# Expert phase: place of the last half-width chunk, and the division of the closing layer-norm and residual work among Pool, Vector and the sync queue

A Trainium2 kernel in raw Bass, reviewed for correctness before it was run.

## The reference

~~~python
import numpy as np
import jax
import jax.numpy as jnp
def _softmax(x, axis=-1):
    return jax.nn.softmax(x, axis=axis)
def _gelu(x):
    return jax.nn.gelu(x, approximate=True)
def _silu(x):
    return jax.nn.silu(x)
def _sigmoid(x):
    return jax.nn.sigmoid(x)
def _layernorm(x, axis=-1, eps=1e-05):
    m = jnp.mean(x, axis=axis, keepdims=True)
    v = jnp.var(x, axis=axis, keepdims=True)
    return (x - m) / jnp.sqrt(v + eps)
def _scatter_add(tgt, idx, src, axis=0):
    return tgt.at[idx].add(src)
def _segment_sum(src, seg, n):
    return jax.ops.segment_sum(src, seg, n)
kernel_name = 'mk_sandwich_d1_jaxref_r4_922294'
def setup_inputs(seed: int=0):
    np.random.seed(seed)
    _w = jnp.asarray
    def _L0_attn_setup():
        import jax, jax.numpy as jnp
        import numpy as np
        IMG_SIZE = 224
        PATCH_SIZE = 16
        CONTEXT_LEN = 79
        LATENT_DIM = 256
        NUM_HEADS = 16
        NUM_PATCHES = (IMG_SIZE // PATCH_SIZE) ** 2
        SEQ_LEN = NUM_PATCHES + CONTEXT_LEN
        BATCH = 8
        def prefix_lm_mask(num_img_patches, total):
            m = np.tril(np.ones((total, total), dtype=np.float32))
            m[:num_img_patches, :num_img_patches] = 1.0
            return jnp.asarray(m)
        key = jax.random.key(seed)
        k_x, k_q, k_k, k_v, k_o, k_b = jax.random.split(key, 6)
        d = LATENT_DIM
        scale = 1.0 / np.sqrt(d)
        return {'x': jax.random.normal(k_x, (BATCH, SEQ_LEN, d), dtype=jnp.float32), 'w_q': jax.random.normal(k_q, (d, d), dtype=jnp.float32) * scale, 'w_k': jax.random.normal(k_k, (d, d), dtype=jnp.float32) * scale, 'w_v': jax.random.normal(k_v, (d, d), dtype=jnp.float32) * scale, 'w_o': jax.random.normal(k_o, (d, d), dtype=jnp.float32) * scale, 'b_o': jax.random.normal(k_b, (d,), dtype=jnp.float32) * 0.01}
    _L0_attn_in = _L0_attn_setup()
    def _L0_ffn_setup():
        import jax, jax.numpy as jnp
        import numpy as np
        E = 8
        TOP_K = 2
        ROUTE_SCALE = 1.0
        ALPHA = 1.702
        LIMIT = 7.0
        D = 256
        F = 256
        B, S = (2, 256)
        def swiglu(h):
            g = jnp.minimum(h[..., ::2], LIMIT)
            l = jnp.clip(h[..., 1::2], -LIMIT, LIMIT)
            return g * jax.nn.sigmoid(ALPHA * g) * (l + 1.0)
        if __name__ == '__main__':
            out = reference(**setup_inputs())
            print(out.shape, out.dtype)
        key = jax.random.key(seed)
        ks = jax.random.split(key, 16)
        sd = 1.0 / np.sqrt(D)
        sf = 1.0 / np.sqrt(F)
        return {'x': jax.random.normal(ks[0], (B, S, D), jnp.float32), 'gate_w': jax.random.normal(ks[1], (E, D), jnp.float32) * sd, 'gate_b': jax.random.normal(ks[2], (E,), jnp.float32) * 0.01, 'w1': jax.random.normal(ks[3], (E, 2 * F, D), jnp.float32) * sd, 'b1': jax.random.normal(ks[4], (E, 2 * F), jnp.float32) * 0.01, 'w3': jax.random.normal(ks[5], (E, 2 * F, D), jnp.float32) * sd, 'b3': jax.random.normal(ks[6], (E, 2 * F), jnp.float32) * 0.01, 'w2': jax.random.normal(ks[7], (E, D, F), jnp.float32) * sf, 'b2': jax.random.normal(ks[8], (E, D), jnp.float32) * 0.01, 'sw1': jax.random.normal(ks[9], (2 * F, D), jnp.float32) * sd, 'sb1': jax.random.normal(ks[10], (2 * F,), jnp.float32) * 0.01, 'sw3': jax.random.normal(ks[11], (2 * F, D), jnp.float32) * sd, 'sb3': jax.random.normal(ks[12], (2 * F,), jnp.float32) * 0.01, 'sw2': jax.random.normal(ks[13], (D, F), jnp.float32) * sf, 'sb2': jax.random.normal(ks[14], (D,), jnp.float32) * 0.01}
    _L0_ffn_in = _L0_ffn_setup()
    _d = {'L0_attn_x': _L0_attn_in['x'], 'L0_attn_w_q': _L0_attn_in['w_q'], 'L0_attn_w_k': _L0_attn_in['w_k'], 'L0_attn_w_v': _L0_attn_in['w_v'], 'L0_attn_w_o': _L0_attn_in['w_o'], 'L0_attn_b_o': _L0_attn_in['b_o'], 'L0_ffn_gate_w': _L0_ffn_in['gate_w'], 'L0_ffn_gate_b': _L0_ffn_in['gate_b'], 'L0_ffn_w1': _L0_ffn_in['w1'], 'L0_ffn_b1': _L0_ffn_in['b1'], 'L0_ffn_w3': _L0_ffn_in['w3'], 'L0_ffn_b3': _L0_ffn_in['b3'], 'L0_ffn_w2': _L0_ffn_in['w2'], 'L0_ffn_b2': _L0_ffn_in['b2'], 'L0_ffn_sw1': _L0_ffn_in['sw1'], 'L0_ffn_sb1': _L0_ffn_in['sb1'], 'L0_ffn_sw3': _L0_ffn_in['sw3'], 'L0_ffn_sb3': _L0_ffn_in['sb3'], 'L0_ffn_sw2': _L0_ffn_in['sw2'], 'L0_ffn_sb2': _L0_ffn_in['sb2']}
    _x0 = _d['L0_attn_x']
    _d['L0_attn_x'] = jax.random.normal(jax.random.fold_in(jax.random.key(seed), 1), (4, 2048, 256), dtype=_x0.dtype)
    del _x0
    return _d
def reference(L0_attn_x, L0_attn_w_q, L0_attn_w_k, L0_attn_w_v, L0_attn_w_o, L0_attn_b_o, L0_ffn_gate_w, L0_ffn_gate_b, L0_ffn_w1, L0_ffn_b1, L0_ffn_w3, L0_ffn_b3, L0_ffn_w2, L0_ffn_b2, L0_ffn_sw1, L0_ffn_sb1, L0_ffn_sw3, L0_ffn_sb3, L0_ffn_sw2, L0_ffn_sb2):
    def _L0_attn_ref(x, w_q, w_k, w_v, w_o, b_o):
        import jax, jax.numpy as jnp
        import numpy as np
        IMG_SIZE = 224
        PATCH_SIZE = 16
        CONTEXT_LEN = 79
        LATENT_DIM = 256
        NUM_HEADS = 16
        NUM_PATCHES = (IMG_SIZE // PATCH_SIZE) ** 2
        SEQ_LEN = NUM_PATCHES + CONTEXT_LEN
        BATCH = 8
        def prefix_lm_mask(num_img_patches, total):
            m = np.tril(np.ones((total, total), dtype=np.float32))
            m[:num_img_patches, :num_img_patches] = 1.0
            return jnp.asarray(m)
        B, S, D = x.shape
        H = NUM_HEADS
        hd = D // H
        q = (x @ w_q.T).reshape(B, S, H, hd).transpose(0, 2, 1, 3)
        k = (x @ w_k.T).reshape(B, S, H, hd).transpose(0, 2, 1, 3)
        v = (x @ w_v.T).reshape(B, S, H, hd).transpose(0, 2, 1, 3)
        scores = jnp.einsum('bhqd,bhkd->bhqk', q, k) / jnp.sqrt(jnp.float32(hd))
        mask = prefix_lm_mask(NUM_PATCHES, S)
        scores = jnp.where(mask == 0, jnp.float32(-jnp.inf), scores)
        attn = jax.nn.softmax(scores, axis=-1)
        ctx = jnp.einsum('bhqk,bhkd->bhqd', attn, v)
        ctx = ctx.transpose(0, 2, 1, 3).reshape(B, S, D)
        return ctx @ w_o.T + b_o
    def _L0_ffn_ref(x, gate_w, gate_b, w1, b1, w3, b3, w2, b2, sw1, sb1, sw3, sb3, sw2, sb2):
        import jax, jax.numpy as jnp
        import numpy as np
        E = 8
        TOP_K = 2
        ROUTE_SCALE = 1.0
        ALPHA = 1.702
        LIMIT = 7.0
        D = 256
        F = 256
        B, S = (2, 256)
        def swiglu(h):
            g = jnp.minimum(h[..., ::2], LIMIT)
            l = jnp.clip(h[..., 1::2], -LIMIT, LIMIT)
            return g * jax.nn.sigmoid(ALPHA * g) * (l + 1.0)
        if __name__ == '__main__':
            out = reference(**setup_inputs())
            print(out.shape, out.dtype)
        inp_shape = x.shape
        xt = x.reshape(-1, D)
        logits = xt @ gate_w.T
        scores = jax.nn.softmax(logits.astype(jnp.float32), axis=-1)
        biased = scores + gate_b.astype(jnp.float32)
        idx = jax.lax.top_k(biased, TOP_K)[1]
        weights = (jnp.take_along_axis(scores, idx, axis=-1) * ROUTE_SCALE).astype(x.dtype)
        cw = jnp.sum(jax.nn.one_hot(idx, E, dtype=x.dtype) * weights[..., None], axis=1)
        h1 = jnp.einsum('td,efd->etf', xt, w1) + b1[:, None, :]
        h3 = jnp.einsum('td,efd->etf', xt, w3) + b3[:, None, :]
        a = swiglu(h1 * h3)
        y = jnp.einsum('etf,edf->etd', a, w2) + b2[:, None, :]
        routed = jnp.einsum('te,etd->td', cw, y)
        sh = swiglu((xt @ sw1.T + sb1) * (xt @ sw3.T + sb3))
        shared = sh @ sw2.T + sb2
        return (routed + shared).reshape(inp_shape)
    x = L0_attn_x
    x = x + _layernorm(_L0_attn_ref(_layernorm(x, axis=-1), L0_attn_w_q, L0_attn_w_k, L0_attn_w_v, L0_attn_w_o, L0_attn_b_o), axis=-1)
    x = x + _layernorm(_L0_ffn_ref(_layernorm(x, axis=-1), L0_ffn_gate_w, L0_ffn_gate_b, L0_ffn_w1, L0_ffn_b1, L0_ffn_w3, L0_ffn_b3, L0_ffn_w2, L0_ffn_b2, L0_ffn_sw1, L0_ffn_sb1, L0_ffn_sw3, L0_ffn_sb3, L0_ffn_sw2, L0_ffn_sb2), axis=-1)
    return x
_drawn_inputs = setup_inputs
def setup_inputs(seed=0):
    import zlib
    import numpy as np
    out = dict(_drawn_inputs(seed))
    spreads = {}
    factors = {'L0_ffn_b1': 8.0,
     'L0_ffn_b3': 8.0,
     'L0_ffn_b2': 21.446,
     'L0_ffn_sb1': 8.0,
     'L0_ffn_sb3': 8.0,
     'L0_ffn_sb2': 8.0}
    for name, (base, spread) in spreads.items():
        noise = np.random.default_rng([zlib.crc32(name.encode()), seed]).standard_normal(out[name].shape)
        drawn = base * np.exp(spread * noise) if base else spread * noise
        out[name] = jnp.asarray(drawn.astype(out[name].dtype))
    for name, factor in factors.items():
        out[name] = (out[name] * factor).astype(out[name].dtype)
    return out
~~~

## The kernel before

This version passed the check below.

Parts that the change does not touch are left out, as marked.

~~~python
from contextlib import ExitStack
import numpy as np
import concourse.bass as bass
from concourse import mybir
P = 128
B, SEQ, D = 4, 2048, 256
T = B * SEQ
H, HD = 16, 16
PREFIX = (224 // 16) ** 2
E, F = 8, 256
KT = D // P
CH = 512
TPC = CH // P
NCH = T // CH
BCH = SEQ // CH
NT = T // P
TEAM = 4
TEAMS = H // TEAM
EPS = 1e-5
LIMIT = 7.0
Q_SLOTS = (0, 0, 1)
K_SLOTS = (0, 1, 0)
SROWS = len(Q_SLOTS) * HD
GUARD = 2
KROWS = SROWS + GUARD
STRIP = 64
MASKED = -1.0e38
VA_W = 32
STRIP_W = 32
GREATEST = 3.0e38
ROUTED = 2 * T // CH + E - 1
NEC = NCH + ROUTED
HALF_CH = CH // 2
WIDE = 2 * T // CH
NARROW_AT = (4, 9, 15, 20, 25, 31, 36)
WIDE_ROWS = WIDE * CH
ROW_SPACE = WIDE_ROWS + len(NARROW_AT) * HALF_CH
def narrow(k):
    return k in NARROW_AT
def region(k):
    before = sum(1 for m in NARROW_AT if m < k)
    return WIDE + before if narrow(k) else k - before
def tiles_of(k):
    return TPC // 2 if narrow(k) else TPC
assert len(NARROW_AT) == ROUTED - WIDE
assert (2 * T + E * (HALF_CH - 1)) // HALF_CH * HALF_CH <= ROW_SPACE
FILL_ROWS = ROUTED * CH
TAIL = 1 + E
LINE = 16
RW = D + LINE
FIRST = 14
AFTER = FIRST + ROUTED
RING = 4
W13 = KT * 2 * 2 * F
W2 = KT * D
WM = W13 + W2
FB = 2 * F // P
WROW = WM + 2 * FB + D
F32 = mybir.dt.float32
F32R = mybir.dt.float32r
BF16 = mybir.dt.bfloat16
I32 = mybir.dt.int32
U32 = mybir.dt.uint32
ALU = mybir.AluOpType
ACT = mybir.ActivationFunctionType
AX_X = mybir.AxisListType.X
assert (2 * T + E * (CH - 1)) // CH <= ROUTED
class Phase:
    def __init__(self, nc, ctx, name):
        self.nc, self.ctx, self.name = nc, ctx, name
        self.sems = []
# ... lines 72 to 76 left out
    def sb(self, name, shape, dt=F32):
        return self.ctx.enter_context(self.nc.sbuf_tensor(f"{self.name}_{name}", shape, dt))
    def sb2(self, name, shape, dt=F32):
        return [self.sb(f"{name}{s}", shape, dt) for s in range(2)]
    def ps(self, name, shape):
        return self.ctx.enter_context(self.nc.psum_tensor(f"{self.name}_{name}", shape, F32))
    def sem(self, name):
        self.sems.append(self.nc.alloc_semaphore(f"{self.name}_{name}"))
# ... lines 85 to 118 left out
def build(nc, x, w_attn, w_gate, b_o, gate_b, w_experts, out):
    def dram(name, shape, dt=F32):
        return nc.dram_tensor(name, shape, dt, kind="Internal").ap()
# ... lines 122 to 139 left out
    with ExitStack() as whole:
# ... lines 141 to 149 left out
        slot = keep.sb("slot", [P, 2, NT], I32)
        expert_of = keep.sb("expert_of", [1, NEC], I32)
        first_rows = keep.sb("first_rows", [P, TPC, RW])
        first_weights = keep.sb("first_weights", [P, WROW])
        x_loaded = [keep.sem(f"rows{b}_loaded") for b in range(RING)]
        w_loaded = keep.sem2("weights_loaded")
        with ExitStack() as first_half:
# ... lines 157 to 162 left out
            with ExitStack() as between:
# ... lines 164 to 171 left out
                with nc.psum_tensor("logits", [P, NT, E], F32) as logits:
# ... lines 173 to 210 left out
def project(nc, ident, power, minus_one, heads_of, norms, wqkv, wo, gw, w_attn, w_gate, guard, x_ch, qk_parts, v_scr,
            qk_stored, v_stored):
    with ExitStack() as ctx:
# ... lines 214 to 249 left out
        with nc.Block() as block:
# ... lines 251 to 402 left out
            def _(dve):
                V = nc.vector
                def measure(n, s):
                    dve.wait_ge(x_loaded[s], n * 16 + 16)
                    dve.wait_ge(shift_done[s], n)
# ... lines 408 to 421 left out
                def step(n, s, nxt, prv):
                    if prv is None:
                        measure(0, 0)
                        cut_weights(range(3))
                        lo(0, 0)
                        measure(0, 1)
                        cut_weights(range(3, 4))
                    if prv is not None:
# ... lines 430 to 438 left out
                    if after(n):
                        measure(n + 1, s)
                    dve.wait_ge(v_stored[s], n * 16)
                    dve.wait_ge(v_done[s], n + 1)
# ... lines 443 to 446 left out
SAFE = 40.0
def find_maxima(nc, ident, norms, qk_parts, guard, qk_stored, v_stored, load_queries, load_keys, load_ones,
                load_first_guard):
    with ExitStack() as ctx:
# ... lines 451 to 471 left out
        HEADS = B * H
        QT = SEQ // P
        LOADS = 2 * len(Q_SLOTS)
# ... lines 475 to 485 left out
        with nc.Block() as block:
            @block.vector
            def _(dve):
                V = nc.vector
# ... lines 490 to 531 left out
        with nc.Block() as block:
# ... lines 533 to 567 left out
            def _(dve):
                V = nc.vector
# ... lines 570 to 604 left out
UNITS = list(units())
LAST_UNIT = {c: max(i for i, u in enumerate(UNITS) if u[0] == c) for c in range(BCH)}
HALVES = TEAM // 2
PLACE = 24
SBUFS = 3
PBUFS = 4
VALUES = 2
COPY = VALUES
TURN = VALUES + 1
FINISH = VALUES + 1
NU = len(UNITS)
ALL_TEAMS = B * TEAMS
LATE_UNIT = UNITS.index((BCH - 1, ((1, 0, 0),), 0))
LATE_BEHIND = {13: 0, 14: 1}
LATE_STEPS = {13: 1, 14: 2, 15: 2, 16: 2, 17: 1, 25: 2, 26: 1, 27: 2, 28: 1, 29: 2, 30: 1, 31: 2, 32: 1}
LATE_USED = NU - 3
def late(u):
    return u >= NU and u % NU == LATE_UNIT
RING_UNITS = [u for u in range(ALL_TEAMS * NU) if not late(u)]
RING_OF = {u: r for r, u in enumerate(RING_UNITS)}
HALF_ORDER, VALUE_ORDER = [], []
# ... lines 626 to 634 left out
USED_AT = {u: at + 1 for at, u in enumerate(VALUE_ORDER)}
HALF_AT = {uh: e for e, uh in enumerate(HALF_ORDER)}
EXPED_AT = {uh: at + 1 for at, uh in enumerate(uh for uh in HALF_ORDER if not late(uh[0]))}
VECTOR_AT = {uh: at for at, uh in enumerate(uh for uh in HALF_ORDER if late(uh[0]))}
LOG2E = 1.4426950408889634
LOWEST = -126.0
ROUND = 1.5 * 2.0 ** 23 + 127.0
POWERS = (-0.6931469775972935, 0.2402224208411893, -0.055507337459397184, 0.009671512697276688, -0.001326472638887228)
POLY = 10
def attend(nc, ident, norms, qk_parts, v_scr, guard, qk_stored, v_stored, ctx_ch, rows_in, sums, load_out_first):
    with ExitStack() as ctx:
# ... lines 646 to 657 left out
        FIRST_LOADS = 2 * 2 * len(Q_SLOTS) + 1
        LOADS = 2 * TEAM * len(Q_SLOTS) + 1 + 2
# ... lines 660 to 711 left out
        ZR = 12
        FILLS = FILL_ROWS // (P * ZR)
        assert FILLS * P * ZR == FILL_ROWS and FILLS < ALL_TEAMS and P * ZR % CH == 0
        SR = (T + CH - FIRST * CH) // P // 2
# ... lines 716 to 767 left out
        with nc.Block() as block:
# ... lines 769 to 885 left out
            def _(dve):
                V = nc.vector
# ... lines 888 to 984 left out
def attention_out(nc, ident, power, minus_one, wo, gw, x_ch, ctx_ch, x1_scr, tok_ch, logits,
                  first_cin, bias, first_loaded):
    with ExitStack() as ctx:
# ... lines 988 to 991 left out
        an = ph.sb2("attn", [P, TPC, D])
        x1 = ph.sb2("x1", [P, TPC, D])
        xn = ph.sb2("xn", [P, TPC, D])
        stats = [ph.sb2(f"stats{i}_", [P, TPC, 6]) for i in range(2)]
# ... lines 996 to 1018 left out
        PROJECT, NORM, ADD, TURN_BACK, LOGITS = 1, 2, 3, 4, 5
        STEPS = NCH + LOGITS
        def chunk(c):
            return 0 <= c < NCH
        with nc.Block() as block:
            @block.sync
            def _(sp):
# ... lines 1026 to 1029 left out
                def load_x(c):
                    if c >= 2:
                        sp.wait_ge(x1_done, c - 1)
                    sp.dma_start(xin[c % 2][:], x_ch[c]).then_inc(x_loaded[c % 2], 16)
                def store(c):
                    sp.wait_ge(x1_done, c + 1)
                    sp.dma_start(x1_scr[c], x1[c % 2][:]).then_inc(x1_stored[c % 2], 16)
                    sp.wait_ge(x_normed, (c + 1) * TPC)
                    sp.dma_start(tok_ch[c], xn[c % 2][:]).then_inc(xn_stored[c % 2], 16)
                for k in range(STEPS):
# ... lines 1040 to 1043 left out
                    if chunk(k - ADD):
                        store(k - ADD)
                for s in range(2):
                    sp.wait_ge(x1_stored[s], NCH // 2 * 16)
# ... lines 1048 to 1102 left out
            def _(act):
# ... lines 1104 to 1123 left out
                def second_norm(c):
                    if c >= 2:
                        act.wait_ge(xn_stored[c % 2], c // 2 * 16)
                        act.wait_ge(n_turned, c - 1)
                    norm(1, c, x1, xn, x_normed)
                for k in range(STEPS):
                    if chunk(k - NORM):
# ... lines 1131 to 1138 left out
            def _(dve):
                V = nc.vector
                dve.wait_ge(first_loaded, 2 * 16)
                def context_lo(c):
                    dve.wait_ge(c_hi, c + 1)
                    V.tensor_tensor(ct[c % 2][1][:], psT[:], ct[c % 2][0][:].bitcast(F32), ALU.subtract)\
                        .then_inc(c_lo, 1)
                def measure(i, c, src):
                    n, s = divmod(c, 2)
                    if n:
                        dve.wait_ge(shift_done[i][s], n)
                    stats_of(nc, dve, src, stats[i][s], mv[i][s], n, s, stats_done[i], stats_seen, mv_done[i])
                def add_bias(c):
# ... lines 1152 to 1157 left out
                    dve.wait_ge(biased, 2 * c + 2)
                    measure(0, c, att[c % 2])
                def residual(c):
                    n, s = divmod(c, 2)
                    dve.wait_ge(a_normed, (c + 1) * TPC)
                    dve.wait_ge(x_loaded[s], n * 16 + 16)
                    if n:
                        dve.wait_ge(x1_stored[s], n * 16)
                        dve.wait_ge(x_normed, (c - 1) * TPC)
                    V.tensor_tensor(x1[s][:], an[s][:], xin[s][:], ALU.add).then_inc(x1_done, 1)
                    dve.wait_ge(x1_done, c + 1)
                    measure(1, c, x1[s])
                for k in range(STEPS):
                    if chunk(k - ADD):
# ... lines 1172 to 1176 left out
def route(nc, ident, gate_b, logits, tails, own, slot, expert_of, load_first):
    with ExitStack() as ctx:
# ... lines 1179 to 1215 left out
        past = ph.sb("past", [P, ROUTED, E + 1])
        eidf = ph.sb("eidf", [1, NEC])
        psp = ph.ps("psp", [P, NT, E])
        pst = ph.ps("pst", [P, NT, E])
# ... lines 1220 to 1223 left out
        with nc.Block() as block:
# ... lines 1225 to 1258 left out
            def _(dve):
                V = nc.vector
# ... lines 1261 to 1329 left out
BOTH_STEP = 18
def experts(nc, ident, tok_ch, rows_in, rin_ch, sum_ch, sums, w_experts, tails, own, slot, expert_of, x1_scr, out_ch,
            first_rows, first_raw, x_loaded, w_loaded):
    with ExitStack() as ctx:
# ... lines 1334 to 1346 left out
        TAILS = 4
# ... lines 1348 to 1350 left out
        PAIRS, EARLY = NCH // 2, 4
        PT = 2 * TPC
        HALVED = (3, PAIRS - 1)
        whole = {p: ph.sb(f"acc{p}", [P, 2, TPC, D])[:] for p in range(3)}
        whole.update({4 + i: chunks_in(wraw[i][:], 2) for i in range(2)})
        whole[6] = chunks_in(u[:].rearrange("p f t -> p (f t)"), 2)
        acc = {p: [ap[:, i] for i in range(2)] for p, ap in whole.items()}
        acc[3] = [ring[b][:, :, 0:D] for b in ((AFTER - 2) % RING, (AFTER - 1) % RING)]
        acc[PAIRS - 1] = [chunks_in(half[:].rearrange("p k t -> p (k t)"), 1)[:, 0] for half in (gs, a)]
        early_x1 = [ph.sb(f"x1_{i}", [P, 2, TPC, D])[:] for i in range(EARLY)]
        x1 = [[x[:, i] for i in range(2)] for x in early_x1] + [
            [chunks_in(part[s][h][:].bitcast(F32).rearrange("p k t -> p (k t)"), 1)[:, 0] for h in range(2)]
            for part in (xt, ah) for s in range(2)]
        stats = ph.sb2("stats", [P, PT, 6])
        mv = ph.sb2("mv", [P, PT, 2])
        std, rstd, shift = (ph.sb2(n, [P, PT]) for n in ("std", "rstd", "shift"))
        root = ph.sb2("root", [P, 3, PT])
        eps = ph.sb("eps", [P, 1])
        eps_made = ph.sem("eps_made")
        STEPS = 3
# ... lines 1371 to 1380 left out
        a_hi, a_lo = ph.sem2("a_hi"), ph.sem2("a_lo")
        y_done, y_biased, y_stored = ph.sem2("y_product"), ph.sem2("y_biased"), ph.sem2("y_stored")
        scattered = [ph.sem(f"rows{b}_scattered") for b in range(RING)]
        added, y_weighed = ph.sem2("results_added"), ph.sem2("y_weighed")
        padded, tailed, picked_done = ph.sem("rows_padded"), ph.sem("tails_added"), ph.sem("weights_picked")
        wgt_done, token_done = ph.sem("weights_ready"), ph.sem("tokens_ready")
        acc_loaded, x1_loaded = ([ph.sem(f"{n}{i}") for i in range(PAIRS)] for n in ("sums_loaded", "x1_loaded"))
        stored = ph.sem("out_stored")
        stats_done, mv_done = ph.sem("stats_done"), ph.sem("mv_done")
        std_done, step_done, rstd_done = ph.sem("std_done"), ph.sem("root_steps"), ph.sem("rstd_done")
        shift_done, normed, y_added = ph.sem("shift_done"), ph.sem("normed"), ph.sem("y_added")
        first_done, second_done = ph.sem("first_chunks_ready"), ph.sem("second_chunks_ready")
        HALF = FIRST // 2
        assert FIRST % 2 == 0 and (NCH - FIRST) % 2 == 0 and NCH - FIRST == 2 and PAIRS == 2 * EARLY
        loads = [c for c in range(NEC) if c < 2 or FIRST <= c < AFTER + 2]
        def new_weights(c):
            return c in loads
# ... lines 1398 to 1416 left out
        SCATTERS = 2 * TPC * NCH
        LEAD = 2 * TPC
# ... lines 1419 to 1423 left out
        with nc.Block() as block:
            @block.gpsimd
            def _(pool):
# ... lines 1427 to 1433 left out
                        .then_inc(tailed, 1)
                    pool.wait_ge(tailed, i + 1)
                    for r in range(2):
                        for j in range(TPC):
                            t = i * TPC + j
                            follow_products(pool, (i * 2 + r) * TPC + j)
                            pool.indirect_dma_start(
                                out=rows_in, out_offset=bass.IndirectOffsetOnAxis(slot[:, r, t:t + 1], 0),
                                in_=ring[b][:, j, :], in_offset=None).then_inc(scattered[b], 16)
                def read_tokens(c):
                    b, n = rows_of(c)
                    pool.wait_ge(x_loaded[b], n * 16)
                    held = tiles_in(c)
                    nc.gpsimd.tensor_copy(token[(c - FIRST) % TAILS][:, 0:held], ring[b][:, 0:held, D])\
                        .then_inc(token_done, 1)
                def add(c):
                    n, s = divmod(c, 2)
                    k = c - FIRST
                    pool.wait_ge(y_weighed[s], routed_tiles(c))
                    for m, d in (divmod(c - 1, 2), divmod(c - 2, 2)):
                        wait_kept(pool, m + 1, d)
                    pool.wait_ge(token_done, k + 1)
                    for j in range(tiles_in(c)):
                        pool.indirect_dma_start(
                            out=sums, out_offset=bass.IndirectOffsetOnAxis(token[k % TAILS][:, j:j + 1], 0),
                            in_=y[s][:, j, :], in_offset=None, compute_op=ALU.add).then_inc(added[s], 16)
                read_tokens(FIRST)
                read_tokens(FIRST + 1)
                for c in range(FIRST, AFTER):
                    if c + 2 < AFTER:
                        read_tokens(c + 2)
                    add(c)
                for m, d in (divmod(AFTER - 1, 2), divmod(AFTER - 2, 2)):
                    wait_kept(pool, m + 1, d)
                last = PAIRS - 1
                for p in range(PAIRS):
                    if p == last - 1:
                        pool.wait_ge(acc_loaded[last], 2 * 16)
                        for i in range(2):
                            c = NEC - 2 + i
                            pool.wait_ge(y_biased[c % 2], c // 2 * 2 + 2)
                            nc.gpsimd.tensor_tensor(acc[last][i], acc[last][i], y[c % 2][:], ALU.add)\
                                .then_inc(y_added, 1)
                    pool.wait_ge(x1_loaded[p], 16 * (1 if p < EARLY else 2))
                    pool.wait_ge(normed, p * PT + TPC)
                    nc.gpsimd.tensor_tensor(acc[p][0], acc[p][0], x1[p][0], ALU.add).then_inc(first_done, 1)
                    pool.wait_ge(normed, (p + 1) * PT)
                    nc.gpsimd.tensor_tensor(acc[p][1], acc[p][1], x1[p][1], ALU.add).then_inc(second_done, 1)
            @block.sync
            def _(sp):
                each = 2 * TPC * 16
                def load_tokens(i):
                    n, b = divmod(i, RING)
                    if i >= RING:
                        sp.wait_ge(turned[i % 2], (i - RING) // 2 + 1)
                        sp.wait_ge(scattered[b], n * each)
                    sp.dma_start(ring[b][:, :, 0:D], tok_ch[i]).then_inc(x_loaded[b], 16)
                def load_early_x1(p):
                    sp.dma_start(runs(early_x1[p]), pair_of(x1_scr, p)).then_inc(x1_loaded[p], 16)
                def load_x1(p):
                    for i in range(2):
                        sp.dma_start(x1[p][i], x1_scr[2 * p + i]).then_inc(x1_loaded[p], 16)
                def load_sums(p):
                    if p not in HALVED:
                        sp.dma_start(runs(whole[p]), pair_of(sum_ch, p)).then_inc(acc_loaded[p], 16)
                        return
                    for i in range(2):
                        sp.dma_start(acc[p][i], sum_ch[2 * p + i]).then_inc(acc_loaded[p], 16)
                def store(p):
                    sp.wait_ge(first_done, p + 1)
                    sp.wait_ge(second_done, p + 1)
                    if p not in HALVED:
                        sp.dma_start(pair_of(out_ch, p), runs(whole[p])).then_inc(stored, 16)
                        return
                    for i in range(2):
                        sp.dma_start(out_ch[2 * p + i], acc[p][i]).then_inc(stored, 16)
                for c in range(NEC):
                    s, k = c % 2, c - FIRST
                    if c < FIRST:
                        if c:
                            load_tokens(c)
                        if c == FIRST - 1:
                            for i in range(FIRST, NCH):
                                load_tokens(i)
                    else:
                        b, _ = rows_of(c)
                        sp.wait_ge(turned[s], (c - RING) // 2 + 1)
                        if k == 0:
                            for d in range(RING):
                                sp.wait_ge(scattered[d], NCH // RING * each)
                        if k >= RING:
                            sp.wait_ge(token_done, min(k - RING + 1, ROUTED))
                            sp.wait_ge(wgt_done, min(k - RING + 1, ROUTED))
                        if c < AFTER:
                            sp.dma_start(ring[b][:, 0:tiles_in(c)], rin_ch[k]).then_inc(x_loaded[b], 16)
                        else:
                            sp.dma_start(ring[b][:, :, 0:D], tok_ch[c - ROUTED]).then_inc(x_loaded[b], 16)
                    if c and new_weights(c):
                        sp.wait_ge(w_lo[s], (loads_to(c) - 1) * 2)
                        sp.wait_ge(w_bias[s], loads_to(c) - 1)
                        e = E
                        if FIRST <= c < AFTER:
                            e = sp.value_load(expert_of[0:1, NCH + region(k):NCH + region(k) + 1], min_val=0, max_val=E)
                        sp.dma_start(wraw[s][:], w_experts[bass.ds(e, 1)].rearrange("a p w -> (a p) w"))\
                            .then_inc(w_loaded[s], 16)
                    if FIRST + 4 <= c < FIRST + 4 + EARLY:
                        load_early_x1(c - FIRST - 4)
                for d in range(2):
                    sp.wait_ge(added[d], routed_tiles(AFTER - 2 + (AFTER + d) % 2) * 16)
                for p in range(EARLY):
                    load_sums(p)
                for d in range(2):
                    sp.wait_ge(w_lo[d], 2 * len([c for c in loads if c % 2 == d]))
                    sp.wait_ge(w_bias[d], len([c for c in loads if c % 2 == d]))
                    load_sums(EARLY + d)
                for c in (NEC - 2, NEC - 1):
                    sp.wait_ge(y_done[c % 2], c // 2 * 2 + 2)
                for p in range(EARLY, PAIRS):
                    if p >= EARLY + 2:
                        load_sums(p)
                    load_x1(p)
                    if p >= EARLY + 1:
                        store(p - EARLY - 1)
                for p in range(PAIRS - EARLY - 1, PAIRS):
                    store(p)
                sp.wait_ge(stored, (PAIRS + len(HALVED)) * 16)
            @block.tensor
            def _(pe):
                def turn(n, s):
                    b, loaded = rows_of(2 * n + s)
                    pe.wait_ge(x_loaded[b], loaded * 16)
                    if s == 1:
                        pe.wait_ge(x_lo[0], n + 1)
                    else:
                        pe.wait_ge(x_lo[1], n)
                    transposes(nc, psT, ring[b][:, :, 0:D], ident, tiles_in(2 * n + s)).then_inc(turned[s], 1)
                def hidden(n, s, blocks):
                    cols = tiles_in(2 * n + s) * P
                    pe.wait_ge(x_lo[s], n + 1)
                    pe.wait_ge(w_lo[s], loads_to(2 * n + s) * 2 - 1)
                    for f in blocks:
                        for which, psum, ready in ((1, ps3, p3), (0, ps1, p1)):
                            reader = h3_done if which else u_done
                            if f >= 2:
                                pe.wait_ge(reader[s], n * FB + f - 1)
                            elif s == 1:
                                pe.wait_ge(reader[0], n * FB + f + 3)
                            else:
                                pe.wait_ge(reader[1], n * FB)
                            i = 0
                            for k in range(KT):
                                for aa, bb in PARTS3:
                                    last = nc.tensor.matmul(psum[f % 2][:, 0:cols], wk(w[s][aa], which, k)[:, f * P:(f + 1) * P],
                                                            xt[s][bb][:, k, 0:cols], start=(i == 0), stop=(i == 5))
                                    i += 1
                            last.then_inc(ready[s], 1)
                def down(n, s):
                    pe.wait_ge(a_lo[s], n + 1)
                    pe.wait_ge(w_lo[s], loads_to(2 * n + s) * 2)
                    w2s = [w[s][i][:, W13:WM].rearrange("p (k d) -> p k d", k=KT) for i in range(2)]
                    for t in range(2):
                        if s == 1:
                            pe.wait_ge(y_biased[0], n * 2 + t + 1)
                        else:
                            pe.wait_ge(y_biased[1], n * 2)
                        each = tiles_in(2 * n + s) // 2
                        for v in range(each):
# ... lines 1601 to 1603 left out
                def step(n, s, nxt, prv):
# ... lines 1605 to 1612 left out
                    if nxt is None:
                        down(n, s)
                in_turn(NEC, step)
            @block.scalar
            def _(act):
# ... lines 1618 to 1627 left out
                def second_weights(n, s):
# ... lines 1629 to 1631 left out
                    nc.scalar.activation(w[s][0][:, W13:], wraw[s][:, W13:WM], ACT.Copy).then_inc(w_hi[s], 1)
                    act.wait_ge(y_biased[s], n * 2)
                    nc.scalar.activation(wb[s][:], wraw[s][:, WM:], ACT.Copy).then_inc(w_bias[s], 1)
                def roots(p):
                    act.wait_ge(mv_done, (p + 1) * PT)
                    if p >= 2:
                        act.wait_ge(step_done, (p - 1) * STEPS)
                    nc.scalar.activation(std[p % 2][:], mv[p % 2][:, :, 1], ACT.Sqrt, bias=eps[:]).then_inc(std_done, 1)
                def norm(p, halves):
                    act.wait_ge(shift_done, p + 1)
                    for i in halves:
                        for j in range(TPC):
                            at = i * TPC + j
                            nc.scalar.activation(acc[p][i][:, j], acc[p][i][:, j], ACT.Identity,
                                                 bias=shift[p % 2][:, at:at + 1], scale=rstd[p % 2][:, at:at + 1])\
                                .then_inc(normed, 1)
                def step(n, s, nxt, prv):
                    c = 2 * n + s
# ... lines 1650 to 1674 left out
                    if prv is not None:
                        store(*prv)
                    act.wait_ge(a_done[s], n + 1)
                    act.wait_ge(y_done[s], n * 2)
                    nc.scalar.activation(ah[s][0][:, :, 0:cols], a[:, :, 0:cols], ACT.Copy).then_inc(a_hi[s], 1)
                def store(n, s):
                    c = 2 * n + s
                    if c >= AFTER:
                        return
                    act.wait_ge(y_biased[s], n * 2 + 2)
                    if c < FIRST:
                        act.dma_start(sum_ch[c], y[s][:]).then_inc(y_stored[s], 16)
                        return
                    act.wait_ge(wgt_done, c - FIRST + 1)
                    for j in range(tiles_in(c)):
                        nc.scalar.activation(y[s][:, j], y[s][:, j], ACT.Copy,
                                             scale=wgt[(c - FIRST) % TAILS][:, j:j + 1]).then_inc(y_weighed[s], 1)
                in_turn(NEC, step)
                act.wait_ge(eps_made, 1)
                roots(0)
                for p in range(PAIRS):
                    norm(p, range(1))
                    if p + 1 < PAIRS:
                        roots(p + 1)
                    norm(p, range(1, 2))
# ... lines 1700 to 1702 left out
            def _(dve):
                V = nc.vector
# ... lines 1705 to 1709 left out
                    V.tensor_tensor(w[s][1][:, 0:W13], wraw[s][:, 0:W13], w[s][0][:, 0:W13].bitcast(F32),
                                    ALU.subtract).then_inc(w_lo[s], 1)
                def rows(n, s):
                    dve.wait_ge(x_hi[s], n + 1)
                    cols = tiles_in(2 * n + s) * P
                    V.tensor_tensor(xt[s][1][:, :, 0:cols], psT[:, :, 0:cols], xt[s][0][:, :, 0:cols].bitcast(F32),
                                    ALU.subtract).then_inc(x_lo[s], 1)
                def second_weights(n, s):
                    if not new_weights(2 * n + s):
                        return
                    dve.wait_ge(w_hi[s], loads_to(2 * n + s) * 2)
                    V.tensor_tensor(w[s][1][:, W13:], wraw[s][:, W13:WM], w[s][0][:, W13:].bitcast(F32),
                                    ALU.subtract).then_inc(w_lo[s], 1)
                def result(n, s):
                    c = 2 * n + s
                    k, b = c - FIRST, c % RING
                    routed = FIRST <= c < AFTER
                    held = tiles_in(c)
                    each = held // 2
                    wait_kept(dve, n, s)
                    if routed:
                        if k >= 2:
                            dve.wait_ge(wgt_done, k - 1)
                        V.tensor_tensor(picked[s][:, 0:held], ring[b][:, 0:held, D + 1:D + 1 + E],
                                        bcast(own[:, region(k)], 1, [P, held, E]), ALU.mult).then_inc(picked_done, 1)
                    for t in range(2):
                        dve.wait_ge(y_done[s], n * 2 + t + 1)
                        V.tensor_tensor(y[s][:, each * t:each * t + each], psY[t][:, 0:each],
                                        bcast(wb[s][:, 2 * FB:], 1, [P, each, D]), ALU.add)\
                            .then_inc(y_biased[s], 1)
                        if routed and t == 0:
                            dve.wait_ge(picked_done, k + 1)
                            V.tensor_reduce(wgt[k % TAILS][:, 0:held], picked[s][:, 0:held], AX_X, ALU.add).then_inc(wgt_done, 1)
                def measure_rows(p, i):
                    dve.wait_ge(acc_loaded[p], 2 * 16 if p in HALVED else 16)
                    if p == PAIRS - 1:
                        dve.wait_ge(y_added, i + 1)
                    if p >= 2:
                        dve.wait_ge(mv_done, (p - 1) * PT)
                    for j in range(TPC):
                        V.bn_stats(stats[p % 2][:, i * TPC + j], acc[p][i][:, j]).then_inc(stats_done, 1)
                def measure_end(p):
                    dve.wait_ge(stats_done, (p + 1) * PT)
                    if p >= 2:
                        dve.wait_ge(shift_done, p - 1)
                        dve.wait_ge(std_done, p - 1)
                    for j in range(PT):
                        V.bn_aggr(mv[p % 2][:, j], stats[p % 2][:, j]).then_inc(mv_done, 1)
                def measure(p):
                    measure_rows(p, 0)
                    measure_rows(p, 1)
                    measure_end(p)
                def invert(p):
                    r = root[p % 2]
                    dve.wait_ge(std_done, p + 1)
                    if p >= 2:
                        dve.wait_ge(rstd_done, p - 1)
                    V.reciprocal(r[:, 0], std[p % 2][:]).then_inc(step_done, 1)
                    dve.wait_ge(step_done, p * STEPS + 1)
                    V.scalar_tensor_tensor(r[:, 1], r[:, 0], -0.5, r[:, 0], ALU.mult, ALU.mult).then_inc(step_done, 1)
                    dve.wait_ge(step_done, p * STEPS + 2)
                    V.scalar_tensor_tensor(r[:, 2], mv[p % 2][:, :, 1], EPS, r[:, 1], ALU.add, ALU.mult)\
                        .then_inc(step_done, 1)
                    dve.wait_ge(step_done, p * STEPS + 3)
                    if p >= 2:
                        dve.wait_ge(normed, (p - 1) * PT)
                    V.scalar_tensor_tensor(rstd[p % 2][:], r[:, 2], 1.5, r[:, 0], ALU.add, ALU.mult).then_inc(rstd_done, 1)
                    dve.wait_ge(rstd_done, p + 1)
                    V.scalar_tensor_tensor(shift[p % 2][:], mv[p % 2][:, :, 0], -1.0, rstd[p % 2][:],
                                           ALU.mult, ALU.mult).then_inc(shift_done, 1)
                def step(n, s, nxt, prv):
                    c = 2 * n + s
                    cols = tiles_in(c) * P
                    if prv is None:
                        first_weights(0, 0)
                        rows(0, 0)
                        second_weights(0, 0)
                    dve.wait_ge(w_bias[s], loads_to(c))
                    for f in range(FB):
                        dve.wait_ge(h3_done[s], n * FB + f + 1)
                        dve.wait_ge(p1[s], n * FB + f + 1)
                        if f == 0 and prv is not None:
                            dve.wait_ge(a_done[prv[1]], prv[0] + 1)
                        V.scalar_tensor_tensor(u[:, f, 0:cols], ps1[f % 2][:, 0:cols], wb[s][:, f:f + 1], h3[f % 2][:, 0:cols],
                                               ALU.add, ALU.mult).then_inc(u_done[s], 1)
                        if f == 0 and nxt is not None:
                            first_weights(*nxt)
                        if f == KT - 1:
                            dve.wait_ge(u_done[s], n * FB + KT)
                            V.tensor_scalar(u[:, 0:KT, 0:cols], u[:, 0:KT, 0:cols], LIMIT, None, ALU.min).then_inc(g_cut[s], 1)
                            if nxt is not None:
                                rows(*nxt)
                        if f == KT and prv is not None:
                            result(*prv)
                    dve.wait_ge(u_done[s], n * FB + FB)
                    V.tensor_scalar(u[:, KT:, 0:cols], u[:, KT:, 0:cols], LIMIT, -LIMIT, ALU.min, ALU.max).then_inc(l_cut[s], 1)
                    dve.wait_ge(gs_done[s], n + 1)
                    dve.wait_ge(l_cut[s], n + 1)
                    V.scalar_tensor_tensor(a[:, :, 0:cols], u[:, KT:, 0:cols], 1.0, gs[:, :, 0:cols], ALU.add, ALU.mult).then_inc(a_done[s], 1)
                    if nxt is not None:
                        second_weights(*nxt)
                    dve.wait_ge(a_hi[s], n + 1)
                    V.tensor_tensor(ah[s][1][:, :, 0:cols], a[:, :, 0:cols], ah[s][0][:, :, 0:cols].bitcast(F32),
                                    ALU.subtract).then_inc(a_lo[s], 1)
                    if nxt is None:
                        result(n, s)
                in_turn(NEC, step)
                measure(0)
                for p in range(PAIRS):
                    invert(p)
                    if p + 1 < PAIRS:
                        measure(p + 1)
def turned(w):
    return w.reshape(D, KT, P).transpose(2, 1, 0)
def expert_rows(w1, b1, w3, b3, w2, b2):
    gates = [w.reshape(KT, P, 2, KT, P).transpose(4, 3, 2, 0, 1).reshape(P, -1) for w in (w1, w3)]
    biases = [b.reshape(KT, P, 2).transpose(1, 2, 0).reshape(P, -1) for b in (b1, b3)]
    return np.concatenate(gates + [turned(w2).reshape(P, -1)] + biases + [np.broadcast_to(b2, (P, D))], axis=1)
def kernel(**inputs):
    import concourse.bacc as bacc
    from concourse.bass_utils import run_bass_kernel_spmd
    nc = bacc.Bacc("TRN2", target_bir_lowering=False, num_devices=1)
    attn = {n: np.asarray(inputs[f"L0_attn_{n}"]) for n in ("x", "w_q", "w_k", "w_v", "w_o", "b_o")}
    ffn = {n: np.asarray(inputs[f"L0_ffn_{n}"]) for n in (
        "gate_w", "gate_b", "w1", "b1", "w3", "b3", "w2", "b2", "sw1", "sb1", "sw3", "sb3", "sw2", "sb2")}
    each = ("w1", "b1", "w3", "b3", "w2", "b2")
    laid = {
        "x": attn["x"],
        "w_attn": np.stack([turned(attn[n]) for n in ("w_q", "w_k", "w_v", "w_o")]),
        "w_gate": ffn["gate_w"].reshape(E, KT, P).transpose(2, 1, 0),
        "b_o": attn["b_o"],
        "gate_b": ffn["gate_b"],
        "w_experts": np.stack([expert_rows(*(ffn[n][e] for n in each)) for e in range(E)]
                              + [expert_rows(*(ffn["s" + n] for n in each))]),
    }
    arrays, args = {}, []
    for name, a in laid.items():
        arrays[name] = np.ascontiguousarray(a)
        args.append(nc.dram_tensor(name, a.shape, mybir.dt.from_np(a.dtype), kind="ExternalInput").ap())
    args.append(nc.dram_tensor("out", (B, SEQ, D), F32, kind="ExternalOutput").ap())
    build(nc, *args)
    r = run_bass_kernel_spmd(nc, [arrays], core_ids=[0])
    return r.results[0]["out"]
~~~

## The change

The change shortens the tail of the expert phase. The last half-width chunk becomes the final routed chunk, so the work just before the last shared-expert chunks is smaller. Vector measures pair 0 while the last down-projection runs, and it takes over from Pool the addition of the last two shared results and the very last residual half. The sync queue issues every remaining load before any store, so that no load waits behind a store.

~~~diff
--- before.py
+++ after.py
@@ -31,9 +31,9 @@
 ROUTED = 2 * T // CH + E - 1
 NEC = NCH + ROUTED
 HALF_CH = CH // 2
 WIDE = 2 * T // CH
-NARROW_AT = (4, 9, 15, 20, 25, 31, 36)
+NARROW_AT = (4, 9, 15, 20, 25, 31, 38)
 WIDE_ROWS = WIDE * CH
 ROW_SPACE = WIDE_ROWS + len(NARROW_AT) * HALF_CH
 def narrow(k):
     return k in NARROW_AT
@@ -1466,18 +1466,13 @@
                 for m, d in (divmod(AFTER - 1, 2), divmod(AFTER - 2, 2)):
                     wait_kept(pool, m + 1, d)
                 last = PAIRS - 1
                 for p in range(PAIRS):
-                    if p == last - 1:
-                        pool.wait_ge(acc_loaded[last], 2 * 16)
-                        for i in range(2):
-                            c = NEC - 2 + i
-                            pool.wait_ge(y_biased[c % 2], c // 2 * 2 + 2)
-                            nc.gpsimd.tensor_tensor(acc[last][i], acc[last][i], y[c % 2][:], ALU.add)\
-                                .then_inc(y_added, 1)
                     pool.wait_ge(x1_loaded[p], 16 * (1 if p < EARLY else 2))
                     pool.wait_ge(normed, p * PT + TPC)
                     nc.gpsimd.tensor_tensor(acc[p][0], acc[p][0], x1[p][0], ALU.add).then_inc(first_done, 1)
+                    if p == last:
+                        break
                     pool.wait_ge(normed, (p + 1) * PT)
                     nc.gpsimd.tensor_tensor(acc[p][1], acc[p][1], x1[p][1], ALU.add).then_inc(second_done, 1)
             @block.sync
             def _(sp):
@@ -1547,15 +1542,14 @@
                     sp.wait_ge(w_bias[d], len([c for c in loads if c % 2 == d]))
                     load_sums(EARLY + d)
                 for c in (NEC - 2, NEC - 1):
                     sp.wait_ge(y_done[c % 2], c // 2 * 2 + 2)
-                for p in range(EARLY, PAIRS):
-                    if p >= EARLY + 2:
-                        load_sums(p)
+                load_sums(PAIRS - 1)
+                load_x1(EARLY)
+                load_sums(EARLY + 2)
+                for p in range(EARLY + 1, PAIRS):
                     load_x1(p)
-                    if p >= EARLY + 1:
-                        store(p - EARLY - 1)
-                for p in range(PAIRS - EARLY - 1, PAIRS):
+                for p in range(PAIRS):
                     store(p)
                 sp.wait_ge(stored, (PAIRS + len(HALVED)) * 16)
             @block.tensor
             def _(pe):
@@ -1742,8 +1736,11 @@
                             V.tensor_reduce(wgt[k % TAILS][:, 0:held], picked[s][:, 0:held], AX_X, ALU.add).then_inc(wgt_done, 1)
                 def measure_rows(p, i):
                     dve.wait_ge(acc_loaded[p], 2 * 16 if p in HALVED else 16)
                     if p == PAIRS - 1:
+                        c = NEC - 2 + i
+                        dve.wait_ge(y_biased[c % 2], c // 2 * 2 + 2)
+                        V.tensor_tensor(acc[p][i], acc[p][i], y[c % 2][:], ALU.add).then_inc(y_added, 1)
                         dve.wait_ge(y_added, i + 1)
                     if p >= 2:
                         dve.wait_ge(mv_done, (p - 1) * PT)
                     for j in range(TPC):
@@ -1811,15 +1808,19 @@
                     dve.wait_ge(a_hi[s], n + 1)
                     V.tensor_tensor(ah[s][1][:, :, 0:cols], a[:, :, 0:cols], ah[s][0][:, :, 0:cols].bitcast(F32),
                                     ALU.subtract).then_inc(a_lo[s], 1)
                     if nxt is None:
+                        measure(0)
                         result(n, s)
                 in_turn(NEC, step)
-                measure(0)
                 for p in range(PAIRS):
                     invert(p)
                     if p + 1 < PAIRS:
                         measure(p + 1)
+                last = PAIRS - 1
+                dve.wait_ge(x1_loaded[last], 2 * 16)
+                dve.wait_ge(normed, PAIRS * PT)
+                V.tensor_tensor(acc[last][1], acc[last][1], x1[last][1], ALU.add).then_inc(second_done, 1)
 def turned(w):
     return w.reshape(D, KT, P).transpose(2, 1, 0)
 def expert_rows(w1, b1, w3, b3, w2, b2):
     gates = [w.reshape(KT, P, 2, KT, P).transpose(4, 3, 2, 0, 1).reshape(P, -1) for w in (w1, w3)]
~~~

## The check

The check is the build for the chip, then a run in the instruction-level simulator with its race detector on. The run must end, and the outputs must be finite and agree with the reference within bounds. The ways it can end:

A. it passes
B. a data race: two accesses to the same memory (SBUF, PSUM or DRAM) that nothing orders, a PSUM bank conflict among them
C. a semaphore race: a wait that different increments can meet, or an increment or clear that is not ordered with a wait and can change what the wait sees
D. deadlock or hang: instructions wait on each other for ever, whether the build finds the cycle, the simulator stops, or the run times out
E. NaN or inf turns up in an output or on the way
F. wrong values: finite, but they differ from the reference by more than the check allows
G. a read of memory that was never written or still holds another tile's data, or an access out of bounds
H. the build refuses the kernel: no space, an operand or instruction that the hardware rules do not allow, or a check of the builder such as low-precision accumulation
I. the chip stops the program with an error

## The review, before the run

**Constants.** `NCH`=16, `ROUTED`=39, `NEC`=55, `FIRST`=14, `AFTER`=53, `PAIRS`=8, `EARLY`=4, `PT`=8.

**`NARROW_AT` 36 to 38.**
- The count stays 7, so `ROW_SPACE` and both asserts hold.
- `region(38)` is 38, and `region(36)` and `region(37)` become 30 and 31. Every region is still visited once.
- The narrow chunk moves from c=50 to c=52. Parity is unchanged, and `tiles_in` and `routed_tiles` are used on all sides.
- Tiles 2 and 3 of `y[0]` were last used by c=50. Result 52 already waits for those adds through `wait_kept`, so result 54 may overwrite them.

**`measure(0)` ahead of the last `result`.**
- It needs `acc_loaded[0]`, which needs `added` through c=52. That needs result 52, weighed by Scalar in step 53.
- The sync loop's waits for c=54 concern the weights of c=52 and the rows of c=50.
- PE's `down` for c=54 waits `y_biased[1]` ≥ 54, which result 53 supplies inside step 54. It does not wait for result 54.
- No cycle arises.

**Earlier loads into reused buffers.** `load_sums(7)` writes `gs` and `a`, `load_sums(6)` writes `u`, and `load_x1` writes `xt` and `ah`. All follow `y_done[1]` ≥ 54 and `y_done[0]` ≥ 56. PE reaches 56 only after `a_lo[0]` ≥ 28, which follows `a_hi`, `a_done` and `gs_done`. Every reader of these buffers has therefore finished. Nothing relied on the stores that used to stand between.

**Shared results on Vector.** `c = NEC - 2 + i` gives 53 and 54, with waits `y_biased[1]` ≥ 54 and `y_biased[0]` ≥ 56. `y_added` is now incremented and waited on by Vector alone, at 1 and 2. Shapes match the old Pool operation.

**Totals.** `first_done` gets 8 from Pool. `second_done` gets 7 from Pool and 1 from Vector. `stored` gets 6 + 4 = 10 DMAs. All final waits can be met.

**Least trust: `second_done`.** It had one producer. Now Pool increments it for p=0..6, and Vector does once for pair 7:
`V.tensor_tensor(acc[last][1], acc[last][1], x1[last][1], ALU.add).then_inc(second_done, 1)`.

The sync queue still treats it as an ordered count, in `sp.wait_ge(second_done, p + 1)`. Vector's increment follows only `x1_loaded[7]` ≥ 32 and `normed` ≥ 64. `normed` comes from Scalar, which waits on Vector's `shift_done` and never on Pool. The `x1_loaded[7]` DMAs are now issued before any store, so they carry no Pool ordering either. Nothing places Vector's increment after Pool's seventh.

For `store(6)` the wait is `second_done` ≥ 7. It can be met by seven Pool increments, or by six from Pool plus Vector's one. In the second case Pool has not finished `acc[6][1] + x1[6][1]`, and the DMA can read that half too early.

`first_done` ≥ 7 does not close this, because Pool issues the first half of pair 6 before the second half. If Pool lags further, the waits of earlier stores are exposed in the same way. Only `store(7)`, which needs all eight, is sound.

The margin is only timing. The Trainium skill's GPSIMD Engine Reference gives about 4.5 µs for a 2048-element two-input fp32 add, hence roughly 2.3 µs for each 1024-element half. Pool may keep up, since Scalar needs eight more activations between `normed` 56 and 64. The values may then be right in one run, but the wait is still ambiguous. A separate semaphore for Vector's half, waited on only in `store(7)`, would remove it.

**Numerics and space.** The additions are the same fp32 operations on another engine, and there are no new buffers.

The most likely report concerns the semaphore itself. The resulting unordered access to `acc[6][1]` is the second possibility.

Chances: A 9%, B 6%, C 79%, D 2%, E 0.5%, F 2%, G 0.5%, H 0.5%, I 0.5%.

Forecast: C

## The result

The version failed with a semaphore race.

~~~text
SemaphoreRace: DVE (I-29815) increments semaphore 184:moe_second_chunks_ready from 7 to 8 and is not ordered after SP (I-20500)'s wait for it >= 1, which can be met by Pool (I-19600) (incremented it to 1) and also by this update: on hardware the wait may pass after either.
~~~

## The repair

A later version passed the same check. Against the failing version:

~~~diff
--- before.py
+++ after.py
@@ -1384,18 +1384,19 @@
         added, y_weighed = ph.sem2("results_added"), ph.sem2("y_weighed")
         padded, tailed, picked_done = ph.sem("rows_padded"), ph.sem("tails_added"), ph.sem("weights_picked")
         wgt_done, token_done = ph.sem("weights_ready"), ph.sem("tokens_ready")
         acc_loaded, x1_loaded = ([ph.sem(f"{n}{i}") for i in range(PAIRS)] for n in ("sums_loaded", "x1_loaded"))
         stored = ph.sem("out_stored")
         stats_done, mv_done = ph.sem("stats_done"), ph.sem("mv_done")
         std_done, step_done, rstd_done = ph.sem("std_done"), ph.sem("root_steps"), ph.sem("rstd_done")
         shift_done, normed, y_added = ph.sem("shift_done"), ph.sem("normed"), ph.sem("y_added")
         first_done, second_done = ph.sem("first_chunks_ready"), ph.sem("second_chunks_ready")
+        last_done = ph.sem("last_chunk_ready")
         HALF = FIRST // 2
         assert FIRST % 2 == 0 and (NCH - FIRST) % 2 == 0 and NCH - FIRST == 2 and PAIRS == 2 * EARLY
         loads = [c for c in range(NEC) if c < 2 or FIRST <= c < AFTER + 2]
         def new_weights(c):
             return c in loads
         def rows_of(c):
             return c % RING, c // RING + 1 if c < FIRST else NCH // RING + (c - FIRST) // RING + 1
         def loads_to(c):
             return sum(1 for d in loads if d <= c and d % 2 == c % 2)
@@ -1490,19 +1491,22 @@
                         sp.dma_start(x1[p][i], x1_scr[2 * p + i]).then_inc(x1_loaded[p], 16)
                 def load_sums(p):
                     if p not in HALVED:
                         sp.dma_start(runs(whole[p]), pair_of(sum_ch, p)).then_inc(acc_loaded[p], 16)
                         return
                     for i in range(2):
                         sp.dma_start(acc[p][i], sum_ch[2 * p + i]).then_inc(acc_loaded[p], 16)
                 def store(p):
                     sp.wait_ge(first_done, p + 1)
-                    sp.wait_ge(second_done, p + 1)
+                    if p < PAIRS - 1:
+                        sp.wait_ge(second_done, p + 1)
+                    else:
+                        sp.wait_ge(last_done, 1)
                     if p not in HALVED:
                         sp.dma_start(pair_of(out_ch, p), runs(whole[p])).then_inc(stored, 16)
                         return
                     for i in range(2):
                         sp.dma_start(out_ch[2 * p + i], acc[p][i]).then_inc(stored, 16)
                 for c in range(NEC):
                     s, k = c % 2, c - FIRST
                     if c < FIRST:
                         if c:
@@ -1813,19 +1817,19 @@
                         result(n, s)
                 in_turn(NEC, step)
                 for p in range(PAIRS):
                     invert(p)
                     if p + 1 < PAIRS:
                         measure(p + 1)
                 last = PAIRS - 1
                 dve.wait_ge(x1_loaded[last], 2 * 16)
                 dve.wait_ge(normed, PAIRS * PT)
-                V.tensor_tensor(acc[last][1], acc[last][1], x1[last][1], ALU.add).then_inc(second_done, 1)
+                V.tensor_tensor(acc[last][1], acc[last][1], x1[last][1], ALU.add).then_inc(last_done, 1)
 def turned(w):
     return w.reshape(D, KT, P).transpose(2, 1, 0)
 def expert_rows(w1, b1, w3, b3, w2, b2):
     gates = [w.reshape(KT, P, 2, KT, P).transpose(4, 3, 2, 0, 1).reshape(P, -1) for w in (w1, w3)]
     biases = [b.reshape(KT, P, 2).transpose(1, 2, 0).reshape(P, -1) for b in (b1, b3)]
     return np.concatenate(gates + [turned(w2).reshape(P, -1)] + biases + [np.broadcast_to(b2, (P, D))], axis=1)
 def kernel(**inputs):
     import concourse.bacc as bacc
     from concourse.bass_utils import run_bass_kernel_spmd
~~~

## Which parts matter

Each of these was run through the same check:

- only the part of the repair at lines 1393 to 1393 (from `HALF = FIRST // 2`) of the failing version: failed with a semaphore race, as before
- the repair without its part at lines 1499 to 1499 (from `sp.wait_ge(second_done, p + 1)`) of the failing version: deadlocked ("DeadlockException: Deadlock detected! / simulate(): machine quiescent with 5 timeline(s) still parked — deadlock: /   core 0 I-20522: parked on SemWait { wait: SyncWait { sync_type: semaphore, id: 184, ant_name: Some("moe_second_chunks_ready"), wait_mode: sem_ge_imm, wait_value: Some(8), wait_reg: None }, receive_overhead_ns: 0 }")
- the repair without its part at lines 1822 to 1822 (from `V.tensor_tensor(acc[last][1], acc[last][1], x1[last][1], ALU.add).then`) of the failing version: failed with a semaphore race, as before

## Why

**The fault.** In the failing version `second_done` (the tool's `moe_second_chunks_ready`) has two producers.
- Pool increments it once for each of pairs 0 to 6. It leaves its loop at `if p == last:` / `break` before the second half of pair 7.
- Vector increments it once, for pair 7: `V.tensor_tensor(acc[last][1], acc[last][1], x1[last][1], ALU.add).then_inc(second_done, 1)`.

The total is 7 + 1 = 8, so every wait can be met. The sync queue, however, uses the count as a position in order: `sp.wait_ge(second_done, p + 1)` in `store(p)`. That reading holds only if the increments come in the order of the pairs.

**What orders Vector's increment.** Vector waits for `x1_loaded[last]` ≥ 32 and `normed` ≥ 64.
- `normed` comes from Scalar, whose closing loop waits on Vector's `shift_done`, `mv_done` and `step_done`, not on Pool's closing additions.
- The loads behind `x1_loaded[7]` are all issued before the first store.

So neither wait puts Vector's increment after any store's wait, or after any of Pool's seven.

**The message.** The only wait for `second_done` ≥ 1 is the one in `store(0)`. Pool's increment to 1 meets it. Vector's increment, not ordered after that wait, could meet it too.

In this run Vector's increment took the count "from 7 to 8", so all seven of Pool's had already arrived. The checker objects to the missing order, not to an early arrival that it saw. The waits for 2 to 7 are open in the same way by the same reading. At `store(6)`, six Pool increments and Vector's one make 7 while Pool may still be writing `acc[6][1]`.

**The repair.** It gives Vector's increment its own semaphore, in three parts:
- the declaration of `last_done`;
- the wait in `store`, which takes `second_done` for p below 7 and `last_done` ≥ 1 for p = 7;
- Vector's `.then_inc(last_done, 1)`.

The runs of parts agree with this.
- The declaration alone leaves the race as before.
- With the declaration and the new wait but Vector still on `second_done`, the race also remains.
- With Vector moved but the old wait kept, the program deadlocks. By the code, Pool stops after its seventh increment, Vector's closing addition increments `last_done` instead, and `store(7)` waits for `second_done` ≥ 8. No instruction is left to supply the eighth.

The parked instruction fits that place. Counting sync-queue instructions from `store(0)`'s wait at I-20500, with three per store and four for the halved pair 3, the second wait of `store(7)` is I-20522. This assumes consecutive numbers and the same numbering in both builds.

**Cure or silence.** It is a cure. `second_done` is again Pool's alone, so ≥ p + 1 means that pair p's second half is added. `store(7)` needs `first_done` ≥ 8 from Pool and `last_done` ≥ 1 from Vector, which together cover both halves.

**What has no part in it.** The repair leaves the new `NARROW_AT`, the earlier `measure(0)`, the shared additions on Vector and the new load order as they are, and the repaired version passes.

The load order does bear on which wait was named. In the old order `load_x1(7)` followed `store(1)`, so the waits for 1 and 2 would have been ordered before Vector's increment and those for 3 to 7 would not. By this reading, restoring that order would not remove the fault (not run).

**Not settled.** No run shows a store reading early data, or how near Vector comes to overtaking Pool. The deadlock text names only one of the five parked timelines.

## On a chip

It can do harm: if Pool falls behind, Vector's increment can complete a count meant for Pool, and the store's DMA can then send out a half to which Pool has not yet added the residual. This rests on the code and on the Trainium skill's page "Trainium Architecture — The Big Picture", which says that engines run in parallel and are synchronised only through semaphores. In the failing run Pool was ahead, so whether a chip would show it is a matter of timing.

## The review in hindsight

The review forecast the right letter and named the right semaphore and line. The deciding step was to list producers as well as totals: "It had one producer. Now Pool increments it for p=0..6, and Vector does once for pair 7". It then asked what places Vector's increment after Pool's, and closed both candidates, `normed` and `x1_loaded[7]`, from the code.

It worked the case out at `store(6)` and ≥ 7, where real harm is nearest. The tool named `store(0)` and ≥ 1. The review covered that only in "the waits of earlier stores are exposed in the same way", under the condition that Pool lags further. The checker needs no lag: it is enough that a second increment could meet the wait and is not ordered after it.

The remedy it proposed, a separate semaphore waited on only in `store(7)`, is the repair that passed.

## What to carry to other kernels

When one trip of a loop's work moves to another engine, look at the semaphore that the trip incremented: a total that still adds up does not show that the increments come in order. If a consumer waits for 1, 2, 3 and so on, ask for each wait which increments could meet it, and what orders the new producer's increment after the waits that are not meant for it. A single producer also has to be checked for increments that can land out of order, as those of DMAs in flight together can. Giving the moved piece its own semaphore worked here, but the increment and the wait had to move together. Moving only the increment deadlocked here, and leaving the increment in place kept the race.
